# A change to a kernel

A Trainium2 kernel in Tile for eight cores. Each change is traced through the code before it is run; then its result is given, and at the end why.

## The inputs

From the reference program:

~~~python
kernel_name = 'mk_decoder_postln_d1_seqx_r4_3c8a14'
~~~

The reference program's inputs, by name, type and shape, before any split over the cores:

~~~text
x: bfloat16 [16, 128, 256]
ctx_1024: bfloat16 [16, 128, 256]
L0_attn_wq: bfloat16 [16, 256, 16]
L0_attn_bq: bfloat16 [16, 1, 16]
L0_attn_wk: bfloat16 [16, 256, 16]
L0_attn_bk: bfloat16 [16, 1, 16]
L0_attn_wv: bfloat16 [16, 256, 16]
L0_attn_bv: bfloat16 [16, 1, 16]
L0_attn_wo: bfloat16 [256, 256]
L0_attn_bo: bfloat16 [256]
L0_xattn_w: bfloat16 [256]
L0_xattn_u: bfloat16 [256]
L0_ffn_Wg: bfloat16 [8, 256]
L0_ffn_W1: bfloat16 [8, 256, 1024]
L0_ffn_b1: bfloat16 [8, 1024]
L0_ffn_W2: bfloat16 [8, 1024, 256]
L0_ffn_b2: bfloat16 [8, 256]
~~~

## The kernel

This version passes the check below.

~~~python
import math
import concourse.bass as bass
import concourse.tile as tile
from concourse import mybir
F32 = mybir.dt.float32
BF = mybir.dt.bfloat16
ALU = mybir.AluOpType
ACT = mybir.ActivationFunctionType
AX = mybir.AxisListType
P = 128
NB = 2
NE = 8
SPLIT = 7
EPS = 1e-5
def input_shard_spec():
    allc = ("core_a", "core_b", "hbm")
    return {"x": (allc, None, None), "ctx_1024": (allc, None, None)}
def kernel(tc, ins, outs):
    nc = tc.nc
    out = outs[0]
    x, ctx = ins["x"], ins["ctx_1024"]
    wq, wk, wv = ins["L0_attn_wq"], ins["L0_attn_wk"], ins["L0_attn_wv"]
    bq, bk, bv = ins["L0_attn_bq"], ins["L0_attn_bk"], ins["L0_attn_bv"]
    wo, bo = ins["L0_attn_wo"], ins["L0_attn_bo"]
    xw, xu = ins["L0_xattn_w"], ins["L0_xattn_u"]
    Wg, W1, b1, W2, b2 = (ins["L0_ffn_" + k] for k in ("Wg", "W1", "b1", "W2", "b2"))
    with (
        tc.sbuf_pool(name="const", bufs=1) as cp,
        tc.sbuf_pool(name="wts", bufs=1) as wp,
        tc.sbuf_pool(name="work", bufs=1) as sp,
        tc.sbuf_pool(name="gel", bufs=3) as gp,
        tc.psum_pool(name="ps", bufs=1) as pp,
    ):
        def psum(k, shape, dt=F32):
            return pp.tile(shape, dt, name=f"bank{k}", tag=f"bank{k}")
        def sb(shape, dt, name):
            return sp.tile(shape, dt, name=name)
        bqk_row = cp.tile([P, 2, 256], BF, name="bqk_row")
        bvo_row = cp.tile([P, 2, 256], BF, name="bvo_row")
        jt = cp.tile([P, 256], BF, name="jt")
        nhalf = cp.tile([P, 1], F32, name="nhalf")
        e0 = cp.tile([P, P], BF, name="e0")
        ident = cp.tile([P, P], BF, name="ident")
        nident = cp.tile([P, P], BF, name="nident")
        identf = cp.tile([P, P], F32, name="identf")
        x_sb = [sb([P, 256], BF, f"x_sb{b}") for b in range(NB)]
        wq_sb, wk_sb, wv_sb = (sb([P, 16, 2, 16], BF, n) for n in ("wq_sb", "wk_sb", "wv_sb"))
        svB = sb([4, P], BF, "svB")
        ctx_sb = sb([P, NB, 256], BF, "ctx_sb")
        wo_sb = sb([P, 2, 256], BF, "wo_sb")
        w1_sb = [wp.tile([P, 2, 1024], BF, name=f"w1_{e}") for e in range(NE)]
        w2_sb = [wp.tile([P, 8, 256], BF, name=f"w2_{e}") for e in range(NE)]
        wg_sb = sb([NE, 256], BF, "wg_sb")
        b1_sb = sb([64, P], BF, "b1_sb")
        b2_sb = sb([NE, 256], BF, "b2_sb")
        def load_qkv(eng, dst, src, h0, h1):
            eng.dma_start(out=dst[:, h0:h1].rearrange("p h j e -> p h (j e)"), in_=src[h0:h1].rearrange("h (p j) e -> p h (j e)", j=2))
        def setup():
            nc.vector.memset(jt[:], 0.0)
            nc.vector.memset(nhalf[:], -0.5)
            nc.vector.memset(bqk_row[:], 0.0)
            nc.vector.memset(bvo_row[:], 0.0)
            nc.vector.memset(e0[:], 0.0)
            nc.vector.memset(e0[0:1, :], 1.0)
            nc.vector.memset(st_all[:, :, 6:8], 0.0)
            nc.vector.memset(st_all[:, :, 8:9], 256 * EPS)
        def loads():
            nc.sync.dma_start(out=x_sb[0][:], in_=x[0])
            load_qkv(nc.scalar, wk_sb, wk, 0, 8)
            load_qkv(nc.sync, wq_sb, wq, 0, 8)
            nc.scalar.dma_start(out=bqk_row[0:1, 0, :], in_=bq.rearrange("h o e -> o (h e)"))
            load_qkv(nc.sync, wk_sb, wk, 8, 16)
            load_qkv(nc.sync, wq_sb, wq, 8, 16)
            nc.sync.dma_start(out=x_sb[1][:], in_=x[1])
            load_qkv(nc.sync, wv_sb, wv, 0, 16)
            nc.sync.dma_start(out=bvo_row[0:1, 0, :], in_=bv.rearrange("h o e -> o (h e)"))
            nc.sync.dma_start(out=wo_sb[:], in_=wo.rearrange("(c p) i -> p c i", p=P))
            nc.sync.dma_start(out=bvo_row[0:1, 1, :], in_=bo.rearrange("(o d) -> o d", o=1))
            nc.sync.dma_start(out=ctx_sb[:], in_=ctx.rearrange("b t d -> t b d"))
            for e in range(NE):
                nc.sync.dma_start(out=w1_sb[e][:], in_=W1[e].rearrange("(k p) f -> p k f", p=P))
                if e == 0:
                    nc.sync.dma_start(out=b1_sb[:], in_=b1.rearrange("e (f p) -> (e f) p", p=P))
                    nc.sync.dma_start(out=wg_sb[:], in_=Wg[:, :])
                    nc.sync.dma_start(out=b2_sb[:], in_=b2[:, :])
                for f in (slice(0, 4), slice(4, 8)) if e > 1 else (slice(0, 8),):
                    nc.sync.dma_start(out=w2_sb[e][:, f], in_=W2[e].rearrange("(f p) d -> p f d", p=P)[:, f])
        def mk_ident(t_, v):
            nc.gpsimd.memset(t_[:], 0.0)
            nc.gpsimd.affine_select(out=t_[:], in_=t_[:], compare_op=ALU.not_equal, fill=v,
                                    base=0, pattern=[[-1, P]], channel_multiplier=1)
        mask = cp.tile([P, 2], F32, name="mask")
        warm = cp.tile([P, 1], F32, name="warm")
        ebase = cp.tile([P, NE], F32, name="ebase")
        v1 = [sb([P, 16, 17], BF, f"v1_{b}") for b in range(NB)]
        tm1 = cp.tile([P, P], F32, name="tm1")
        As = [sb([P, 2, P], BF, f"As{b}") for b in range(NB)]
        Bs = [sb([P, 2, P], BF, f"Bs{b}") for b in range(NB)]
        st_all = sb([P, 6, 9], F32, "st")
        st = [st_all[:, i] for i in range(6)]
        def pool_setup():
            nc.gpsimd.dma_start(out=bqk_row[0:1, 1, :], in_=bk.rearrange("h o e -> o (h e)"))
            mk_ident(ident, 1.0)
            mk_ident(nident, -1.0)
            nc.gpsimd.dma_start(out=svB[0:2, :], in_=xw.rearrange("(c p) -> c p", c=2))
            nc.gpsimd.dma_start(out=svB[2:4, :], in_=xu.rearrange("(c p) -> c p", c=2))
            for b in range(NB):
                nc.gpsimd.memset(v1[b][:, :, 16:17], 1.0)
            mk_ident(identf, 1.0)
            nc.gpsimd.iota(tm1[:, 1:P], pattern=[[1, P - 1]], base=0, channel_multiplier=0,
                           allow_small_or_imprecise_dtypes=True)
            nc.gpsimd.memset(tm1[:, 0:1], 0.0)
            nc.gpsimd.memset(ebase[:], math.e)
            for t_ in As + Bs:
                nc.gpsimd.memset(t_[:, :, 0:2], 0.0)
        def ln_stats(i, src):
            nc.vector.bn_stats(st[i][:, 0:6], src)
            return ln_aggr(i)
        def ln_aggr(i):
            mv = sb([P, 2], F32, f"mv{i}")
            nc.vector.bn_aggr(mv[:], st[i])
            rstd = sb([P, 1], F32, f"rstd{i}")
            nc.gpsimd.tensor_tensor(out=rstd[:], in0=mv[:, 1:2], in1=nhalf[:], op=ALU.pow)
            return mv, rstd
        def ln_apply(ms, src, dst):
            nc.vector.tensor_scalar(out=dst, in0=src, scalar1=ms[0][:, 0:1], scalar2=ms[1][:], op0=ALU.subtract, op1=ALU.mult)
        xT = [sb([P, 2, P], BF, f"xT{b}") for b in range(NB)]
        qT = [sb([P, 2, P], BF, f"qT{b}") for b in range(NB)]
        km = [sb([P, 2, 2, P], BF, f"km{b}") for b in range(NB)]
        m = [sb([P, 16], BF, f"m{b}") for b in range(NB)]
        PT = [sb([P, 4, 4, P], BF, f"PT{b}") for b in range(NB)]
        ps_s, ps_t, ps_o, ps_y, ps_x1, ps_y2, ps_x2 = {}, {}, {}, {}, {}, {}, {}
        x1, x2, lnv = {}, {}, {}
        wq_c = sb([P, 2, 256], BF, "wq_c")
        wk_c = sb([P, 2, 256], BF, "wk_c")
        def junk(n, k, w=256):
            ps = psum(k, [P, 256])
            for _ in range(n):
                nc.tensor.matmul(ps[:, 0:w], lhsT=jt[:, 0:P], rhs=jt[:, 0:w], start=True, stop=True)
        def masks():
            for par in range(2):
                nc.vector.reduce_sum(mask[:, par:par + 1], ident[:].rearrange("p (a b e) -> p b a e", b=2, e=16)[:, par], axis=AX.XY)
        def xpose(b, k):
            ps = psum(k, [P, 2, P], BF)
            for j in range(2):
                nc.tensor.transpose(ps[:, j], x_sb[b][:].rearrange("p (d j) -> p j d", j=2)[:, j], ident[:])
            (nc.scalar.copy if b else nc.vector.tensor_copy)(xT[b][:], ps[:])
        def wcopy(dst, src, g=None):
            gs, hs = (slice(0, 256), slice(0, 16)) if g is None else (slice(g * P, (g + 1) * P), slice(8 * g, 8 * g + 8))
            nc.vector.tensor_copy(dst[:, :, gs].rearrange("p j (h e) -> p j h e", e=16), src[:, hs].rearrange("p h j e -> p j h e"))
        ps_q, ps_k = {}, {}
        def proj_q(b, g, k=None):
            if k is not None:
                ps_q[b] = psum(k, [P, 2, P])
            gs = slice(g * P, (g + 1) * P)
            for j in range(2):
                nc.tensor.matmul(ps_q[b][:, g], lhsT=wq_c[:, j, gs], rhs=xT[b][:, j], start=(j == 0), stop=False)
            nc.tensor.matmul(ps_q[b][:, g], lhsT=bqk_row[:, 0, gs], rhs=e0[:], start=False, stop=True)
        def q_copy(b, g=None):
            if g is None:
                nc.vector.tensor_copy(qT[b][:], ps_q[b][:])
            else:
                nc.scalar.copy(qT[b][:, g], ps_q[b][:, g])
        def proj_k(b, g, k):
            ps_k[b, g] = psum(k, [P, P])
            gs = slice(g * P, (g + 1) * P)
            for j in range(2):
                nc.tensor.matmul(ps_k[b, g][:], lhsT=wk_c[:, j, gs], rhs=xT[b][:, j], start=(j == 0), stop=False)
            nc.tensor.matmul(ps_k[b, g][:], lhsT=bqk_row[:, 1, gs], rhs=e0[:], start=False, stop=True)
        def kmask(b, g, act):
            if act:
                for par in range(2):
                    nc.scalar.activation(km[b][:, par, g], ps_k[b, g][:], ACT.Copy, scale=mask[:, par:par + 1])
            else:
                nc.vector.tensor_tensor(out=km[b][:, :, g], in0=ps_k[b, g][:].unsqueeze(1).to_broadcast([P, 2, P]),
                                        in1=mask[:].unsqueeze(2).to_broadcast([P, 2, P]), op=ALU.mult)
        ps_v = {}
        def proj_v(b, k):
            ps_v[b] = psum(k, [P, 16, 16])
            for j in range(2):
                nc.tensor.matmul(ps_v[b][:], lhsT=xT[b][:, j], rhs=wv_sb[:, :, j, :], start=(j == 0), stop=False)
            nc.tensor.matmul(ps_v[b][:], lhsT=e0[:], rhs=bvo_row[:, 0].rearrange("p (h e) -> p h e", e=16), start=False, stop=True)
        def v_copy(b):
            (nc.scalar.copy if b else nc.vector.tensor_copy)(v1[b][:, :, 0:16], ps_v[b][:])
        woT = sb([P, 2, 256], BF, "woT")
        ctxT = sb([P, 2, NB, P], BF, "ctxT")
        ed = sb([P, 2, 2], F32, "ed")
        eu = sb([P, 2], F32, "eu")
        tme = sb([P, 2, P], F32, "tme")
        svT = sb([P, 4], F32, "svT")
        ps_wo = {}
        def out_weights(k):
            ps_wo[0] = psum(k, [P, 2, 256], BF)
            for c in range(2):
                for i in range(2):
                    nc.tensor.transpose(ps_wo[0][:, i, c * P:(c + 1) * P], wo_sb[:, c, i * P:(i + 1) * P], ident[:])
        def wo_copy():
            nc.scalar.copy(woT[:], ps_wo[0][:])
        def scan_weights(k):
            ps_sv = psum(k, [P, 4], BF)
            nc.tensor.transpose(ps_sv[:], svB[:], ident[:4, :4])
            nc.scalar.copy(svT[:], ps_sv[:])
        def scan_exps():
            nc.scalar.activation(eu[:], svT[:, 2:4], ACT.Exp)
            nc.scalar.activation(ed[:, 0], svT[:, 0:2], ACT.Exp, scale=-1.0)
            nc.scalar.activation(ed[:, 1], svT[:, 0:2], ACT.Exp)
            for c in range(2):
                nc.gpsimd.tensor_scalar(out=tme[:, c], in0=tm1[:], scalar1=eu[:, c:c + 1], scalar2=None, op0=ALU.mult)
        def ctx_xpose(k):
            ps_ct = psum(k, [P, 2, NB, P], BF)
            ps_wo[1] = ps_ct
            for c in range(2):
                for b in range(NB):
                    nc.tensor.transpose(ps_ct[:, c, b], ctx_sb[:, b, c * P:(c + 1) * P], ident[:])
        def ctx_copy():
            nc.scalar.copy(ctxT[:], ps_wo[1][:])
        def score(b, r, k, gs=(0, 1)):
            rows = slice(32 * r, 32 * r + 32)
            ps = psum(k, [P, 2, 2, P])
            for g in gs:
                ps_s[b, r, g] = ps
                nc.tensor.matmul(ps[:, g], lhsT=qT[b][rows, g], rhs=km[b][rows, :, g], start=True, stop=True)
        def rowmax(b, r, g=None):
            gs = slice(0, 2) if g is None else slice(g, g + 1)
            nc.vector.reduce_max(m[b][:, 4 * r:4 * r + 4].rearrange("p (g h) -> p g h", g=2)[:, gs], ps_s[b, r, g or 0][:, gs], axis=AX.X)
        def score_t(b, r, k):
            rows = slice(32 * r, 32 * r + 32)
            ps_t[b, r] = psum(k, [P, 4, P])
            for i in range(4):
                nc.tensor.matmul(ps_t[b, r][:, i], lhsT=km[b][rows, i % 2, i // 2], rhs=qT[b][rows, i // 2],
                                 start=(i == 0), stop=False, skip_group_check=True)
        def submax(b, r, exp=True):
            for i in range(4):
                nc.tensor.matmul(ps_t[b, r][:, i], lhsT=m[b][:, 4 * r + i:4 * r + i + 1].to_broadcast([P, P]), rhs=nident[:],
                                 start=False, stop=(i == 3), skip_group_check=True)
            if exp:
                softexp(b, r)
        def softexp(b, r):
            nc.scalar.activation(PT[b][:, r], ps_t[b, r][:], ACT.Exp, scale=0.25)
        def pv(b, r, k=None):
            if k is not None:
                ps_o[b] = psum(k, [P, 16, 17])
            for i in range(4):
                h = 8 * (i // 2) + 2 * r + i % 2
                nc.tensor.matmul(ps_o[b][:, h], lhsT=PT[b][:, r, i], rhs=v1[b][:, h], start=True, stop=True)
        attT = {}
        att = [sb([P, 16, 16], BF, f"att{b}") for b in range(NB)]
        rs = [sb([P, 16, 1], F32, f"rs{b}") for b in range(NB)]
        def heads(t_, js):
            return t_[:].rearrange("p (g j) e -> p g j e", g=2)[:, :, js]
        def recip(b, js=slice(0, 8)):
            nc.vector.reciprocal(heads(rs[b], js), heads(ps_o[b], js)[:, :, :, 16:17])
        def normalize(b, js=slice(0, 8)):
            o = heads(ps_o[b], js)[:, :, :, 0:16]
            nc.vector.tensor_tensor(out=heads(att[b], js), in0=o, in1=heads(rs[b], js).to_broadcast(o.shape), op=ALU.mult)
        ps_yj = {}
        def junk_y(b, n):
            for _ in range(n):
                nc.tensor.matmul(ps_yj[b], lhsT=jt[:, 0:P], rhs=jt[:], start=False, stop=False, skip_group_check=True)
        def y_init(b, k):
            ps = psum(k, [P, 2, 256])
            ps_y[b], ps_yj[b] = ps[:, 0], ps[:, 1]
            nc.tensor.matmul(ps_y[b], lhsT=ident[:], rhs=x_sb[b][:], start=True, stop=False)
            nc.tensor.matmul(ps_y[b], lhsT=e0[:], rhs=bvo_row[:, 1], start=False, stop=False)
        def att_xpose(b, k):
            ps_at = psum(k, [P, 2, P], BF)
            for c in range(2):
                nc.tensor.transpose(ps_at[:, c], att[b][:].rearrange("p h e -> p (h e)")[:, c * P:(c + 1) * P], ident[:])
            attT[b] = sb([P, 2, P], BF, f"attT{b}")
            nc.scalar.copy(attT[b][:], ps_at[:])
        def y_proj(b):
            for c in range(2):
                nc.tensor.matmul(ps_y[b], lhsT=attT[b][:, c], rhs=woT[:, c], start=False, stop=(c == 1))
        def ln1_bn(b):
            nc.vector.bn_stats(st[b][:, 0:6], ps_y[b])
        def ln1_aggr(b):
            lnv[b] = ln_aggr(b)
        def gelu_table():
            nc.scalar.activation(warm[:], nhalf[:], ACT.Gelu_apprx_tanh)
        def ln1_stats(b):
            lnv[b] = ln_stats(b, ps_y[b])
        def ln1(b, cs=(0, 1)):
            if b not in x1:
                x1[b] = sb([P, 256], F32, f"x1_{b}")
            w = slice(cs[0] * P, cs[-1] * P + P)
            ln_apply(lnv[b], ps_y[b][:, w], x1[b][:, w])
            nc.gpsimd.tensor_copy(x1b[b][:, w], x1[b][:, w])
        x1b = [sb([P, 256], BF, f"x1b{b}") for b in range(NB)]
        def x1_xpose(b, k, cs=(0, 1)):
            ps = psum(k, [P, 2, P])
            for c in cs:
                ps_x1[b, c] = ps
                nc.tensor.transpose(ps[:, c], x1[b][:, c * P:(c + 1) * P], identf[:])
        EK, ENK, KV, T1, Y = ([sb([P, 2, P], BF, f"{n}{b}") for b in range(NB)] for n in ("EK", "ENK", "KV", "T1_", "Y"))
        def exps(b, cs):
            for c in cs:
                nc.scalar.activation(ENK[b][:, c], ps_x1[b, c][:, c], ACT.Exp, scale=-1.0, bias=svT[:, 2 + c:3 + c])
                nc.scalar.activation(EK[b][:, c], ps_x1[b, c][:, c], ACT.Exp)
        def t1(b):
            nc.gpsimd.tensor_tensor(out=T1[b][:], in0=EK[b][:], in1=tme[:], op=ALU.mult)
        th, tp, tn, tr = (sb([P, 2, P], F32, n) for n in ("th", "tp", "tn", "tr"))
        def tanhs(b):
            nc.scalar.activation(th[:], ps_x1[b, 0][:], ACT.Tanh, scale=0.125)
        def tanh_ratio(b):
            nc.vector.tensor_scalar(out=tp[:], in0=th[:], scalar1=1.0, scalar2=None, op0=ALU.add)
            nc.vector.tensor_scalar(out=tn[:], in0=th[:], scalar1=-1.0, scalar2=1.0, op0=ALU.mult, op1=ALU.add)
            nc.vector.tensor_tensor(out=tr[:], in0=tp[:], in1=tn[:], op=ALU.mult)
            nc.vector.reciprocal(tr[:], tr[:])
            for t_ in (tp, tn):
                nc.gpsimd.tensor_tensor(out=t_[:], in0=t_[:], in1=t_[:], op=ALU.mult)
        def exps_of_tanh(b):
            for t_, eng, dst in ((tp, nc.vector, EK[b]), (tn, nc.gpsimd, ENK[b])):
                eng.tensor_tensor(out=t_[:], in0=t_[:], in1=tr[:], op=ALU.mult)
                eng.tensor_tensor(out=t_[:], in0=t_[:], in1=t_[:], op=ALU.mult)
                if dst is EK[b]:
                    eng.tensor_tensor(out=dst[:], in0=t_[:], in1=t_[:], op=ALU.mult)
            nc.gpsimd.tensor_tensor(out=tn[:], in0=tn[:], in1=tn[:], op=ALU.mult)
            t1(b)
        def enk_of_tanh(b):
            for c in range(2):
                nc.vector.tensor_scalar(out=ENK[b][:, c], in0=tn[:, c], scalar1=eu[:, c:c + 1], scalar2=None, op0=ALU.mult)
        def scan(b, dst, i, src, c):
            nc.vector.tensor_tensor_scan(out=dst[b][:, c, 2:P], data0=ed[:, i, c:c + 1].to_broadcast([P, P - 2]),
                                         data1=src[b][:, c, 1:P - 1], initial=0.0, op0=ALU.mult, op1=ALU.add)
        def scan_b(b, cs=(0, 1)):
            for c in cs:
                scan(b, Bs, 1, ENK, c)
        def kv(b, cs=(0, 1)):
            w = slice(cs[0], cs[-1] + 1)
            nc.vector.tensor_tensor(out=KV[b][:, w], in0=EK[b][:, w], in1=ctxT[:, w, b], op=ALU.mult)
        def kvb(b):
            nc.vector.tensor_tensor(out=Y[b][:], in0=KV[b][:], in1=Bs[b][:], op=ALU.mult)
        def scan_a(b, cs=(0, 1)):
            for c in cs:
                scan(b, As, 0, KV, c)
        def y2_x1(b, k):
            ps_y2[b] = psum(k, [P, 2, P])
            nc.tensor.matmul(ps_y2[b][:].rearrange("p c d -> p (c d)"), lhsT=ident[:], rhs=x1b[b][:], start=True, stop=False,
                             skip_group_check=True)
        def y2_part(b, t_, last=False):
            for c in range(2):
                nc.tensor.matmul(ps_y2[b][:, c], lhsT=t_[b][:, c], rhs=ident[:], start=False,
                                 stop=(last and c == 1), skip_group_check=True)
        def ln2_bn(b):
            nc.vector.bn_stats(st[2 + b][:, 0:6], ps_y2[b][:].rearrange("p c d -> p (c d)"))
        def ln2_aggr(b):
            lnv[b] = ln_aggr(2 + b)
        def ln2_stats(b):
            lnv[b] = ln_stats(2 + b, ps_y2[b][:].rearrange("p c d -> p (c d)"))
        def ln2(b):
            x2[b] = sb([P, 256], BF, f"x2_{b}")
            ln_apply(lnv[b], ps_y2[b][:].rearrange("p c d -> p (c d)"), x2[b][:])
        x2T = [sb([P, 2, P], BF, f"x2T{b}") for b in range(NB)]
        x2TT = sb([P, 2, NB, P], BF, "x2TT")
        def x2_xpose(b, k):
            ps = psum(k, [P, 2, P], BF)
            for c in range(2):
                nc.tensor.transpose(ps[:, c], x2[b][:, c * P:(c + 1) * P], ident[:])
            ps_x2[b] = ps
        def x2T_copy(b):
            nc.vector.tensor_copy(x2TT[:, :, b], ps_x2[b][:])
        wgT = sb([P, 2, NE], BF, "wgT")
        b1T = sb([P, 64], F32, "b1T")
        def ffn_weights(k):
            ps = psum(k, [P, 80], BF)
            for c in range(2):
                nc.tensor.transpose(ps[:, c * NE:(c + 1) * NE], wg_sb[:, c * P:(c + 1) * P], ident[:NE, :NE])
            nc.tensor.transpose(ps[:, 16:80], b1_sb[:], ident[:64, :64])
            nc.scalar.copy(wgT[:], ps[:, 0:16].rearrange("p (c e) -> p c e", c=2))
            nc.scalar.copy(b1T[:], ps[:, 16:80])
        G, acc, ge, GT = {}, {}, {}, {}
        def gate1(b, k):
            ps_lg = psum(k, [P, NE])
            for c in range(2):
                nc.tensor.matmul(ps_lg[:], lhsT=x2TT[:, c, b], rhs=wgT[:, c], start=(c == 0), stop=(c == 1))
            mx = sb([P, 1], F32, f"mx{b}")
            nc.vector.reduce_max(mx[:], ps_lg[:], axis=AX.X)
            lg = sb([P, NE], F32, f"lg{b}")
            nc.vector.tensor_scalar(out=lg[:], in0=ps_lg[:], scalar1=mx[:], scalar2=None, op0=ALU.subtract)
            ge[b] = sb([P, NE], F32, f"ge{b}")
            nc.gpsimd.tensor_tensor(out=ge[b][:], in0=ebase[:], in1=lg[:], op=ALU.pow)
        def gate2(b):
            gs = sb([P, 1], F32, f"gs{b}")
            nc.vector.reduce_sum(gs[:], ge[b][:], axis=AX.X)
            nc.vector.reciprocal(gs[:], gs[:])
            G[b] = sb([P, NE], F32, f"G{b}")
            nc.vector.tensor_scalar(out=G[b][:], in0=ge[b][:], scalar1=gs[:], scalar2=None, op0=ALU.mult)
        def gate3(b, k):
            ps_gt = psum(k, [NE, P])
            nc.tensor.transpose(ps_gt[:], G[b][:], identf[:])
            GT[b] = sb([NE, P], BF, f"GT{b}")
            nc.vector.tensor_copy(GT[b][:], ps_gt[:])
        def gate4(b, k):
            ps_b = psum(k, [P, 256])
            nc.tensor.matmul(ps_b[:], lhsT=GT[b][:], rhs=b2_sb[:], start=True, stop=True)
            nc.vector.tensor_tensor(out=acc[b][:], in0=ps_b[:], in1=acc[b][:], op=ALU.add)
        gel, ps_e, ps_h1 = {}, {}, {}
        segs = [(e, (0,)) for e in range(SPLIT)] + [(e, (0, 1)) for e in range(SPLIT, NE)] + [(e, (1,)) for e in range(SPLIT)]
        units = [(s, u) for s in range(len(segs)) for u in range(2 * len(segs[s][1]))]
        def fts(s):
            return 4 // len(segs[s][1])
        def up(i):
            s, u = units[i]
            e, bs = segs[s]
            n, w = len(bs), fts(s)
            if u == 0:
                gel[s] = gp.tile([P, 8, n, P], BF, name="gel", tag="gel")
            ps_h = psum(i % 3, [P, w, n, P])
            rhs = x2TT[:] if n == 2 else x2TT[:, :, bs[0]:bs[0] + 1]
            for f in range(w):
                ft = w * u + f
                for k in range(2):
                    nc.tensor.matmul(ps_h[:, f], lhsT=w1_sb[e][:, k, ft * P:(ft + 1) * P], rhs=rhs[:, k], start=(k == 0), stop=(k == 1))
            ps_h1[i] = ps_h
        def up_gelu(i):
            s, u = units[i]
            e, bs = segs[s]
            w, ps_h = fts(s), ps_h1[i]
            for f in range(w):
                ft = w * u + f
                nc.scalar.activation(gel[s][:, ft], ps_h[:, f], ACT.Gelu_apprx_tanh, bias=b1T[:, e * 8 + ft:e * 8 + ft + 1])
        def down(i):
            s, u = units[i]
            e, bs = segs[s]
            w = fts(s)
            for j, b in enumerate(bs):
                if u == 0:
                    ps_e[b] = psum(3 + 2 * b + s % 2, [P, 256])
                for ft in range(w * u, w * u + w):
                    nc.tensor.matmul(ps_e[b][:], lhsT=gel[s][:, ft, j], rhs=w2_sb[e][:, ft], start=(ft == 0), stop=(ft == 7))
            if w * u + w == 8:
                for b in bs:
                    prev = acc.get(b, x2[b])
                    if b not in acc:
                        acc[b] = sb([P, 256], F32, f"acc{b}")
                    nc.vector.scalar_tensor_tensor(out=acc[b][:], in0=ps_e[b][:], scalar=G[b][:, e:e + 1], in1=prev[:], op0=ALU.mult, op1=ALU.add)
        def finish(b, halves):
            mine = sb([P, 256], BF, f"mine{b}")
            if halves == 1:
                ms = ln_stats(4 + b, acc[b][:])
            else:
                nc.scalar.activation(warm[:], nhalf[:], ACT.Abs_reciprocal_sqrt)
                nc.vector.bn_stats(st[4 + b][:, 0:6], acc[b][:])
                ms = (sb([P, 2], F32, f"mv{4 + b}"), sb([P, 1], F32, f"rstd{4 + b}"))
                nc.vector.bn_aggr(ms[0][:], st[4 + b])
                nc.scalar.activation(ms[1][:], ms[0][:, 1:2], ACT.Abs_reciprocal_sqrt)
            ln_apply(ms, acc[b][:], mine[:])
            n = P // halves
            every = [sb([P, 8, 256], BF, f"every{b}_{h}") for h in range(halves)]
            parts = [slice(h * n, (h + 1) * n) for h in range(halves)]
            with tc.collective(replica_groups=[list(range(8))], shared_outs=[e[r] for e, r in zip(every, parts)],
                               sems=halves, stream=b) as cc:
                for h, r in enumerate(parts):
                    cc.remote_dma_broadcast_einops(every[h][r], mine[r], remote_sem=cc.sems[h], repeat="R p f -> S p R f")
                for h, r in enumerate(parts):
                    cc.wait_inc(cc.sems[h], 16, acquire=[every[h][r]])
            for h, r in enumerate(parts):
                nc.sync.dma_start(out=out.rearrange("(r b) t d -> b t r d", b=NB)[b, r], in_=every[h][r])
        ET = mybir.EngineType
        with tc.manual_schedule(engines={ET.PE, ET.Activation, ET.DVE, ET.SP, ET.Pool}):
            setup()
            loads()
            pool_setup()
            nc.scalar.activation(warm[:], nhalf[:], ACT.Exp)
            junk(8, 3)
            masks()
            xpose(0, 7)
            junk(3, 3)
            wcopy(wk_c, wk_sb, 0)
            proj_k(0, 0, 4)
            wcopy(wq_c, wq_sb, 0)
            proj_q(0, 0, 6)
            q_copy(0, 0)
            kmask(0, 0, False)
            junk(1, 3)
            wcopy(wk_c, wk_sb, 1)
            wcopy(wq_c, wq_sb, 1)
            for r in range(4):
                score(0, r, r, (0,))
            proj_k(0, 1, 5)
            kmask(0, 1, True)
            proj_q(0, 1)
            q_copy(0, 1)
            xpose(1, 7)
            junk(3, 4)
            for r in range(4):
                rowmax(0, r, 0)
            for r in range(4):
                score(0, r, 4 + r, (1,))
            for r in range(4):
                score_t(0, r, r)
            for r in range(4):
                rowmax(0, r, 1)
            submax(0, 0)
            proj_v(0, 4)
            submax(0, 1)
            v_copy(0)
            submax(0, 2)
            proj_q(1, 0, 5)
            proj_q(1, 1)
            q_copy(1)
            submax(0, 3)
            proj_k(1, 0, 6)
            kmask(1, 0, False)
            proj_k(1, 1, 7)
            kmask(1, 1, True)
            for r in range(3):
                pv(0, r, None if r else 0)
            out_weights(1)
            scan_weights(4)
            wo_copy()
            scan_exps()
            recip(0, slice(0, 6))
            normalize(0, slice(0, 6))
            pv(0, 3, 2)
            y_init(0, 3)
            recip(0, slice(6, 8))
            normalize(0, slice(6, 8))
            for r in range(4):
                score(1, r, 4 + r)
            rowmax(1, 0)
            att_xpose(0, 0)
            score_t(1, 0, 1)
            score_t(1, 1, 2)
            y_proj(0)
            rowmax(1, 1)
            submax(1, 0)
            ln1_bn(0)
            ln1_aggr(0)
            submax(1, 1)
            score_t(1, 2, 4)
            score_t(1, 3, 5)
            rowmax(1, 2)
            ctx_xpose(0)
            ctx_copy()
            ln1(0, (0,))
            ln1(0, (1,))
            submax(1, 2, exp=False)
            rowmax(1, 3)
            x1_xpose(0, 6, (0,))
            exps(0, (0,))
            x1_xpose(0, 2, (1,))
            exps(0, (1,))
            t1(0)
            softexp(1, 2)
            proj_v(1, 3)
            submax(1, 3)
            ffn_weights(7)
            v_copy(1)
            gelu_table()
            scan_b(0, (0,))
            kv(0, (0,))
            scan_b(0, (1,))
            kv(0, (1,))
            kvb(0)
            scan_a(0)
            junk(4, 1)
            y2_x1(0, 0)
            y2_part(0, T1)
            y2_part(0, Y)
            y2_part(0, As, last=True)
            for r in range(4):
                pv(1, r, None if r else 7)
            y_init(1, 6)
            ln2_bn(0)
            ln2_aggr(0)
            recip(1)
            normalize(1)
            junk(3, 1)
            att_xpose(1, 5)
            junk(3, 1)
            ln2(0)
            x2_xpose(0, 3)
            x2T_copy(0)
            y_proj(1)
            ln1_stats(1)
            mid = {0: [lambda: gate1(0, 7), lambda: ln1(1)], 2: [lambda: x1_xpose(1, 5), lambda: tanhs(1)]}
            extra = {
                1: [lambda: gate2(0)],
                2: [lambda: tanh_ratio(1)],
                4: [lambda: gate3(0, 7), lambda: exps_of_tanh(1)],
                6: [lambda: kv(1), lambda: scan_a(1)],
                8: [lambda: gate4(0, 7), lambda: enk_of_tanh(1), lambda: scan_b(1), lambda: kvb(1)],
                10: [lambda: y2_x1(1, 5), lambda: y2_part(1, As), lambda: y2_part(1, T1)],
                11: [lambda: y2_part(1, Y, last=True), lambda: ln2_bn(1), lambda: ln2_aggr(1), lambda: ln2(1)],
                13: [lambda: x2_xpose(1, 7), lambda: x2T_copy(1)],
                14: [lambda: gate1(1, 7)],
                16: [lambda: gate2(1)],
                17: [lambda: gate3(1, 7)],
                22: [lambda: gate4(1, 7)],
            }
            n = len(units)
            lag = 2
            done0 = 2 * SPLIT + 4 * (NE - SPLIT)
            for i in range(n + lag):
                if i < n:
                    up(i)
                    for f in mid.get(i, []):
                        f()
                    up_gelu(i)
                for f in extra.get(i, []):
                    f()
                if i >= lag:
                    down(i - lag)
                    if i - lag == done0 - 1:
                        finish(0, 1)
            finish(1, 2)
~~~

## The check

Each version is built for the chip and then run in the instruction-level simulator with its race detector on. The run must end, and the outputs must be finite and agree with the reference within bounds. A version can fail by a data race, a semaphore race, a deadlock, NaN or inf, wrong values, a read of memory that it has not written, or a refusal by the build. The simulator fills memory that was never written with NaN and refuses most reads of bytes that still belong to an earlier tile. Tile gives a tile its slot at its first write; tiles of one tag take their slots in the order in which the code first writes them, while other ready work may be reordered; a deadlock over slots is found when the kernel is built.

## Change 1, to the kernel above

~~~diff
--- before.py
+++ after.py
@@ -10,7 +10,7 @@
 P = 128
 NB = 2
 NE = 8
-SPLIT = 7
+SPLIT = 8
 EPS = 1e-5
 def input_shard_spec():
     allc = ("core_a", "core_b", "hbm")
@@ -262,12 +262,14 @@
             ps_y[b], ps_yj[b] = ps[:, 0], ps[:, 1]
             nc.tensor.matmul(ps_y[b], lhsT=ident[:], rhs=x_sb[b][:], start=True, stop=False)
             nc.tensor.matmul(ps_y[b], lhsT=e0[:], rhs=bvo_row[:, 1], start=False, stop=False)
-        def att_xpose(b, k):
+        def att_xpose(b, k, cs=(0, 1)):
             ps_at = psum(k, [P, 2, P], BF)
-            for c in range(2):
+            for c in cs:
                 nc.tensor.transpose(ps_at[:, c], att[b][:].rearrange("p h e -> p (h e)")[:, c * P:(c + 1) * P], ident[:])
-            attT[b] = sb([P, 2, P], BF, f"attT{b}")
-            nc.scalar.copy(attT[b][:], ps_at[:])
+            w = slice(cs[0], cs[-1] + 1)
+            if b not in attT:
+                attT[b] = sb([P, 2, P], BF, f"attT{b}")
+            nc.scalar.copy(attT[b][:, w], ps_at[:, w])
         def y_proj(b):
             for c in range(2):
                 nc.tensor.matmul(ps_y[b], lhsT=attT[b][:, c], rhs=woT[:, c], start=False, stop=(c == 1))
@@ -507,42 +509,46 @@
             for r in range(3):
                 pv(0, r, None if r else 0)
             out_weights(1)
-            scan_weights(4)
             wo_copy()
-            scan_exps()
             recip(0, slice(0, 6))
             normalize(0, slice(0, 6))
             pv(0, 3, 2)
             y_init(0, 3)
+            scan_weights(0)
             recip(0, slice(6, 8))
             normalize(0, slice(6, 8))
             for r in range(4):
                 score(1, r, 4 + r)
             rowmax(1, 0)
-            att_xpose(0, 0)
+            att_xpose(0, 0, (0,))
+            att_xpose(0, 2, (1,))
+            junk_y(0, 3)
+            y_proj(0)
+            scan_exps()
             score_t(1, 0, 1)
             score_t(1, 1, 2)
-            y_proj(0)
-            rowmax(1, 1)
+            rowmax(1, 1, 0)
+            ln1_bn(0)
             submax(1, 0)
-            ln1_bn(0)
             ln1_aggr(0)
+            rowmax(1, 1, 1)
             submax(1, 1)
             score_t(1, 2, 4)
-            score_t(1, 3, 5)
-            rowmax(1, 2)
+            rowmax(1, 2, 0)
             ctx_xpose(0)
             ctx_copy()
             ln1(0, (0,))
             ln1(0, (1,))
-            submax(1, 2, exp=False)
-            rowmax(1, 3)
+            junk(2, 6)
+            rowmax(1, 2, 1)
             x1_xpose(0, 6, (0,))
             exps(0, (0,))
-            x1_xpose(0, 2, (1,))
+            x1_xpose(0, 0, (1,))
             exps(0, (1,))
             t1(0)
-            softexp(1, 2)
+            score_t(1, 3, 5)
+            submax(1, 2)
+            rowmax(1, 3, 0)
             proj_v(1, 3)
             submax(1, 3)
             ffn_weights(7)
@@ -552,6 +558,7 @@
             kv(0, (0,))
             scan_b(0, (1,))
             kv(0, (1,))
+            rowmax(1, 3, 1)
             kvb(0)
             scan_a(0)
             junk(4, 1)
@@ -574,20 +581,20 @@
             x2T_copy(0)
             y_proj(1)
             ln1_stats(1)
-            mid = {0: [lambda: gate1(0, 7), lambda: ln1(1)], 2: [lambda: x1_xpose(1, 5), lambda: tanhs(1)]}
+            mid = {0: [lambda: gate1(0, 7), lambda: ln1(1)], 3: [lambda: x1_xpose(1, 5), lambda: tanhs(1)]}
             extra = {
                 1: [lambda: gate2(0)],
-                2: [lambda: tanh_ratio(1)],
-                4: [lambda: gate3(0, 7), lambda: exps_of_tanh(1)],
-                6: [lambda: kv(1), lambda: scan_a(1)],
-                8: [lambda: gate4(0, 7), lambda: enk_of_tanh(1), lambda: scan_b(1), lambda: kvb(1)],
-                10: [lambda: y2_x1(1, 5), lambda: y2_part(1, As), lambda: y2_part(1, T1)],
-                11: [lambda: y2_part(1, Y, last=True), lambda: ln2_bn(1), lambda: ln2_aggr(1), lambda: ln2(1)],
-                13: [lambda: x2_xpose(1, 7), lambda: x2T_copy(1)],
-                14: [lambda: gate1(1, 7)],
-                16: [lambda: gate2(1)],
-                17: [lambda: gate3(1, 7)],
-                22: [lambda: gate4(1, 7)],
+                3: [lambda: tanh_ratio(1)],
+                5: [lambda: gate3(0, 7), lambda: exps_of_tanh(1)],
+                7: [lambda: kv(1), lambda: scan_a(1)],
+                9: [lambda: gate4(0, 7), lambda: enk_of_tanh(1), lambda: scan_b(1), lambda: kvb(1)],
+                11: [lambda: y2_x1(1, 5), lambda: y2_part(1, As), lambda: y2_part(1, T1)],
+                12: [lambda: y2_part(1, Y, last=True), lambda: ln2_bn(1), lambda: ln2_aggr(1), lambda: ln2(1)],
+                14: [lambda: x2_xpose(1, 7), lambda: x2T_copy(1)],
+                16: [lambda: gate1(1, 7)],
+                18: [lambda: gate2(1)],
+                20: [lambda: gate3(1, 7)],
+                23: [lambda: gate4(1, 7)],
             }
             n = len(units)
             lag = 2
~~~

### Trace

1. The diff, hunk by hunk.
- `SPLIT = 8`: alters `segs`, `units`, `done0` and the banks used by `down`.
- `att_xpose(b, k, cs)`: partial transposes and partial writes of `attT[b]`, one bank per call.
- Schedule for batch 1: `scan_weights` moves to bank 0 and `scan_exps` moves later. `att_xpose(0, ...)` is split over banks 0 and 2. `junk_y(0, 3)` is added on bank 3 and `junk(2, 6)` on bank 6. `x1_xpose(0, ., (1,))` moves from bank 2 to 0, `score_t(1, 3, 5)` moves later, and `rowmax(1, 1..3)` is split in halves that write `m[1]`.
- `rowmax(1, 3, 1)` is placed after `kv(0, (1,))`.
- `mid`/`extra`: entries shift by 1 to 3 trips; banks 5 and 7.

2. `SPLIT = 8`. The segments are 8 of `(0,)`, none of `(0, 1)`, and 8 of `(1,)`. Each has 2 units, so there are 32 units. `done0` = 2*8 + 4*0 = 16, and `finish(0, 1)` follows `down(15)`, the last unit of segment 7. Batch 0 then has all eight experts. Does batch 1 start too early? `up(16)` at i=16 reads `x2TT[:, :, 1:2]`, written by `x2T_copy(1)` at i=14. `down(17)` at i=19 reads `G[1]`, made by `gate2(1)` at i=18. `gate4(1, 7)` at i=23 reads `acc[1]`, created at i=19, and `GT[1]` from i=20. All are written earlier.

3. Batch 0 gates: `gate2(0)` at i=1 precedes `down(1)` at i=3. `gate4(0, 7)` at i=9 finds `acc[0]` from i=3. Bank 5: `x1_xpose(1, 5)` at i=3, `y2_x1(1, 5)` at i=11, `ln2(1)` reading at i=12, then `down(16)` with s=8 taking 3+2+0=5 at i=18. These do not overlap. Bank 7 takes turns among the gates and `x2_xpose(1, 7)` at i=14, each read before the next is written.

4. `scan_weights(0)`: bank 0 held `ps_o[0]`, read by `recip(0, slice(0, 6))` and `normalize(0, slice(0, 6))` above. `pv(0, 3, 2)` has already rebound `ps_o[0]` to bank 2 for heads 6, 7, 14 and 15, which are exactly `js` 6:8. `svT` is written before `scan_exps`, and `eu` before `tme`. This closes on order in the code with Tile's tracked dependencies.

5. Split `att_xpose`. The first call has `w = slice(0, 1)` and writes `attT[0][:, 0:1]`; the second has `w = slice(1, 2)` and finds `attT[0]` present. Only written halves of `ps_at` are copied. Bank 2 was read by `normalize(0, slice(6, 8))` earlier. The later default call for b=1 gives `slice(0, 2)`. `y_proj(0)` then finds both chunks.

6. `junk_y(0, 3)`: does it harm `ps_y[0]`, which shares bank 3? `y_init` gave `start=True` once on columns 0:256. `junk_y` has `start=False` on columns 256:512. The Trainium skill's PSUM page says that only a `first_mm` matmul clears bits, so the partial sum in `ps_y[0]` survives. `jt` is zero and the upper half is never read.

7. `scan_exps` now sits before batch 1's `submax` on ScalarE; its inputs exist. `score_t(1, 0, 1)` takes bank 1 after `wo_copy`, `score_t(1, 1, 2)` takes bank 2 after the second attT copy, and `score_t(1, 2, 4)` takes bank 4 after `rowmax(1, 0)`. For r=1, both `rowmax(1, 1, 0)` and `rowmax(1, 1, 1)` stand before `submax(1, 1)`.

8. `junk(2, 6)`: bank 6 holds `ps_s[1, 2]` from `score(1, 2, 6)`, and `rowmax(1, 2, 1)` is issued after the junk. The new tile needs the old one's release, which needs that later VectorE read. Is there a cycle? Earlier VectorE work is `rowmax(1, 2, 0)` and two `ln1` calls, which need bank 3, `lnv[0]` and no result of the junk. So TensorE can wait while VectorE reaches the read. No cycle appears in the printed lines, provided the engines advance independently.

9. After it, `x1_xpose(0, 6, (0,))` follows the junk, and `x1_xpose(0, 0, (1,))` follows `ctx_copy` of bank 0. `score_t(1, 3, 5)` takes bank 5 after both `rowmax(1, 1, .)`. `submax(1, 2)` comes after `rowmax(1, 2, 0)` and `rowmax(1, 2, 1)`, so columns 8..11 of `m[1]` are written.

10. r=3 is next. `rowmax(1, 3, 0)` writes group 0 of `m[1][:, 12:16]`, columns 12 and 13. Then come `proj_v(1, 3)` and `submax(1, 3)`. The latter loops i=0..3 with `lhsT=m[b][:, 4 * r + i:4 * r + i + 1]`, which is columns 12, 13, 14 and 15. Who has written 14 and 15? Only `rowmax(1, 3, 1)` would, and it stands after `ffn_weights(7)`, `v_copy(1)`, `gelu_table()`, both `scan_b` and both `kv` calls. No memset of `m[1]` is printed.

11. Could tracked dependencies pull that write forward? The read is traced first, so the later write is ordered after it as a write after read, not before it. TensorE therefore reads columns 14 and 15 of a tile whose bytes nothing wrote. `m[1]` has its own name and one slot, so no earlier iteration supplies values. The fill is NaN: were the read let through, `ps_t[1, 3][:, 2:4]` would become NaN, then `PT[1][:, 3, 2:4]`, then heads 14 and 15 of batch 1 through `pv(1, 3)`.

12. `ffn_weights(7)` also precedes the last reader of bank 7, `rowmax(1, 3, 1)`. The VectorE work before that reader needs `ENK[0]`, `EK[0]`, `ctxT` and `ed`, all from earlier ScalarE work. As in step 8, the wait resolves without a cycle.

13. Weighing. The unwritten read in step 10 occurs on every schedule. The slot waits of steps 8 and 12 are only possible refusals, should the builder allocate strictly in global code order. The forecast is failure on the read of never-written columns of `m[1]` by `submax(1, 3)`; NaN is the same fault seen one step later.

Verdict before the run: it reads memory that it has not written, or goes out of bounds (chance of passing: 4 in 100).

### Result

The version read memory that it had not written, or went out of bounds.

~~~text
concourse.bass_interp.WorkerFailure: Worker process crashed during simulation: 1 (exit code 1), 2 (exit code 1), 3 (exit code 1), 4 (exit code 1), 5 (exit code 1), 6 (exit code 1), 7 (exit code 1), 8 (exit code 1)
Worker 1 raised RuntimeError: Attempt to read data for sbuf tensor m1_162 (id: 59) accessed memory that's uninitialized
(The other workers' errors are in this exception's `raised`, and on stderr.)
~~~

## Trying a fix

Steps 10 and 11 of the trace found this. The named tensor `m1_162` is `m[1]`: `submax(1, 3)` reads its columns 14 and 15 before the relocated `rowmax(1, 3, 1)` writes them. That half must be traced earlier, which also keeps the exponential before `gelu_table()`.

~~~diff
--- before.py
+++ after.py
@@ -550,4 +550,5 @@
             submax(1, 2)
             rowmax(1, 3, 0)
+            rowmax(1, 3, 1)
             proj_v(1, 3)
             submax(1, 3)
@@ -559,5 +560,4 @@
             scan_b(0, (1,))
             kv(0, (1,))
-            rowmax(1, 3, 1)
             kvb(0)
             scan_a(0)
~~~

All 16 columns of `m[1]` are now written before their `submax` reads. The moved reduction needs only `score(1, 3, 7)`, which stands earlier, and bank 7 is now read in full before `ffn_weights(7)` takes it. No tile is added. The other split, `rowmax(1, 2, 1)`, already precedes its `submax`. The unpatched version reached simulation, so its slot waits built; a fault later in the run could still have been hidden, but none is found. Chance of passing: 90 in 100.

The patched version passed the check.

The pass bears out that the fault was `rowmax(1, 3, 1)` standing after `submax(1, 3)`; the patched version was not run on a chip. The patch cures it, but both r=3 halves now stand together, so the split there and the place of the second half after both `kv` calls are given up. Moving `submax(1, 3)` below `rowmax(1, 3, 1)`, before `pv(1, 3)`, would also put the writer first. "The other split, `rowmax(1, 2, 1)`" is not the only one: r=1 is split too, and `rowmax(1, 1, 1)` precedes `submax(1, 1)`.

## Why change 1 failed

The rule comes from the message and the code: in this kernel a matmul's read needs, for every column it reads, an earlier writer in code order. In the first kernel an undivided `rowmax(1, 3)` stood before `submax(1, 3)`.

A chip would be exposed too: the subtracted maximum would be leftover bytes. A moderate value cancels in the normalization, since numerator and ones column share it; an extreme or NaN value ruins heads 14 and 15 of batch 1 (not run).

The trace in hindsight. The forecast was right, by the real cause. Step 10 decided it, and step 11 rightly closed the escape through reordering.

A slip in step 1: "entries shift by 1 to 3 trips". `gate2(0)` stays at 1 and the `mid` entry at 0 stays; the other entries do shift by 1 to 3. The same step heads its schedule item "for batch 1", but `att_xpose(0, ...)`, `junk_y(0, 3)` and `x1_xpose(0, ., (1,))` in it belong to batch 0. Step 6 overstates the PSUM page: the page says that a transpose of 2-byte elements clears the bank's bits as well. No transpose writes bank 3 between `y_init(0, 3)` and `y_proj(0)`, so the step's conclusion stands.

The run reached simulation, so the slot doubts of steps 8 and 12 did not stop the build. The patched version still has `junk(2, 6)` ahead of `rowmax(1, 2, 1)`, so step 8's order is no fault under this check. Step 12's order is gone there: `ffn_weights(7)` follows `rowmax(1, 3, 1)`.

To carry over. When a reduction that filled a whole slice is split into parts and moved, check for every consumer that each column its loop indexes has its writer earlier in the code.
